# A change to a kernel

A Trainium2 kernel in raw Bass for eight cores. Each change is traced through the code before it is run; then its result is given, and at the end why.

## The inputs

From the reference program:

~~~python
kernel_name = 'mk_audio_tower_d1_tok_audfeat512_r4_d1e34b'
~~~

The reference program's inputs, by name, type and shape, before any split over the cores:

~~~text
x: float32 [32, 256, 23]
L0_tok_W: float32 [128, 115]
L0_tok_b: float32 [128]
L0_tok_gamma: float32 [128]
L0_tok_beta: float32 [128]
L0_attn_W_dq: float32 [128, 64]
L0_attn_W_uq: float32 [64, 128]
L0_attn_W_qr: float32 [64, 16]
L0_attn_W_dkv: float32 [128, 85]
L0_attn_W_ukv: float32 [85, 256]
L0_attn_W_kr: float32 [128, 16]
L0_attn_W_o: float32 [128, 128]
L0_attn_q_ln_g: float32 [64]
L0_attn_q_ln_b: float32 [64]
L0_attn_kv_ln_g: float32 [85]
L0_attn_kv_ln_b: float32 [85]
L0_ffn_gw1: float32 [128, 64]
L0_ffn_gb1: float32 [64]
L0_ffn_gw2: float32 [64, 8]
L0_ffn_gb2: float32 [8]
L0_ffn_we1: float32 [8, 128, 256]
L0_ffn_be1: float32 [8, 256]
L0_ffn_we2: float32 [8, 256, 128]
L0_ffn_be2: float32 [8, 128]
~~~

## The kernel

This version passes the check below. Parts that the changes do not touch are left out, as marked.

~~~python
from contextlib import ExitStack
import numpy as np
import concourse.bass as bass
from concourse import mybir
F32 = mybir.dt.float32
F32R = mybir.dt.float32r
BF16 = mybir.dt.bfloat16
ALU = mybir.AluOpType
ACT = mybir.ActivationFunctionType
AX = mybir.AxisListType
CORES = 8
B_ALL, T_IN, D_IN = 32, 256, 23
B = B_ALL // CORES
CTX = 5
T = T_IN - (CTX - 1)
TILE = T // 2
K_IN = CTX * D_IN
K_PAD = 120
D = 128
N_TOK = B * T
CH = 2 * T
N_CH = N_TOK // CH
CONV_CH = B_ALL * T // CH
CT = CH // TILE
HEADS, DH, R = 8, 16, 2
DQ = DH + R
Q_PROJ, KV_PROJ = D // 2, 2 * D // 3
ROT = HEADS * R
EXPERTS, HID = 8, 256
EPS = 1e-5
SCALE = float(1.0 / np.sqrt(np.float32(DQ)))
STACK = 3 * DQ
SLOT = 64
PROJ_W = 3 * D + 4 * ROT
STAT_W = D + Q_PROJ + KV_PROJ + 1
FRAME_PARTS = (1, 1, 2, 3, 3, 3, 3)
RING = 3
FOLD = 10
W_PIECES = 8
UNITS = N_CH * EXPERTS
ACTS = 8
WIDE = 256
GROUPS = ((0, 1), (1, B))
WARM = (8, 5, 8, 3, 8, 11, 6, 8, 8, 4)
PREPARED = 10
PACK = (("wdq", D, Q_PROJ), ("wdkv", D, KV_PROJ + 1), ("wkr", D, 2 * ROT), ("wo_t", D, D), ("eye", 128, 128),
        ("centre", D, D), ("wq_raw", Q_PROJ, D + 2 * ROT), ("wk_raw", KV_PROJ, 2 * D), ("q_gb", Q_PROJ, 2),
        ("kv_gb", KV_PROJ, 2))
FFN_PACK = (("be1", D, 2 * EXPERTS), ("be2", D, EXPERTS), ("gw1", D, 64), ("gb1", 64, 1), ("gw2", 65, EXPERTS))
TOKEN_PACK = (("trig", TILE, 2 * 4 * ROT), ("rank", TILE, EXPERTS))
R_EXP, R_DIFF, R_END = 2, 13, 24
def width(pack):
    return sum(cols for _, _, cols in pack)
def columns(tile, pack):
    views, at = {}, 0
    for name, rows, cols in pack:
        views[name] = tile[0:rows, at:at + cols]
        at += cols
    return views
def wait(eng, sem, value):
    if value > 0:
        eng.wait_ge(sem, value)
def build(nc, A, out):
    ctx = ExitStack()
    with ctx:
        def sb(name, shape, dt=F32, where=ctx):
            return where.enter_context(nc.sbuf_tensor(name, shape, dt))
        def sem(name):
            return ctx.enter_context(nc.semaphore(name))
# ... lines 70 to 74 left out
        masks = sb("masks", [TILE, 5, TILE], BF16)
        bkv_wide = sb("bkv_wide", [KV_PROJ, TILE])
        idle = sb("idle", [128, 512], BF16)
        pick = sb("pick", [D, EXPERTS, D], F32R)
        be2_two = sb("be2_two", [D, D])
        be2_hi = sb("be2_hi", [D, D], F32R)
        be2_lo = sb("be2_lo", [D, D], F32R)
        vecs = sb("vecs", [D, 16])
        bn = sb("bn", [D, CONV_CH, 6])
        bn_mv = sb("bn_mv", [D, 2])
# ... lines 85 to 91 left out
        cell = sb("cell", [128, 2])
        held = sb("held", [1, 2])
        eye_r = sb("eye_r", [TILE, TILE], F32R)
# ... lines 95 to 110 left out
        xl = sb("xl", [D, N_TOK], F32R)
        rt = [sb(f"rt{i}", [TILE, CT, EXPERTS]) for i in range(6)]
        rs = sb("rs", [TILE, 6, CT])
        cat = sb("cat", [TILE, CT, D], F32R)
        comb_t = [sb(f"comb_t{c}", [D, CH], F32R) for c in range(N_CH)]
        st2 = sb("st2", [TILE, 4, CT])
        xn = sb("xn", [TILE, CT, D])
        gh = sb("gh", [65, CH])
        total = [sb(f"total{i}", [D, CH]) for i in range(N_CH)]
        x_tok = [sb(f"x_tok{i}", [TILE, 2, 2, HEADS, DQ]) for i in range(2)]
        rope = [sb(f"rope{i}", [TILE, 2, 2, 2, ROT]) for i in range(2)]
        stack_mem = [sb(f"stack{i}", [128, 8 * T + WIDE - T], F32R) for i in range(3)]
        stack = [x[:, 0:8 * T].rearrange("p (s j t) -> p s j t", s=2, j=4) for x in stack_mem]
        neg_max = [sb(f"neg_max{i}", [TILE, 2, 2, 4]) for i in range(2)]
        neg_max_t = [sb(f"neg_max_t{i}", [HEADS, T], F32R) for i in range(2)]
        sq2 = sb("sq2", [TILE, CT, D])
        wk_g = sb("wk_g", [KV_PROJ, 2 * D])
        with ExitStack() as raw_mem:
            w1_raw = sb("w1_raw", [D, EXPERTS * HID], where=raw_mem)
            pick_raw = sb("pick_raw", [2 * EXPERTS, EXPERTS, D], where=raw_mem)
            ones = sb("ones", [128, TILE], where=raw_mem)
            bq_wide = sb("bq_wide", [Q_PROJ, TILE], where=raw_mem)
            yq_t = sb("yq_t", [Q_PROJ, D], where=raw_mem)
            yk_t = sb("yk_t", [KV_PROJ, D], where=raw_mem)
            wq_g = sb("wq_g", [Q_PROJ, D + 2 * ROT], where=raw_mem)
        act_f = [sb(f"act_f{i}", [D, 2, CH]) for i in range(4)]
        with ExitStack() as conv_mem:
            def cb(name, shape, dt=F32):
                return sb(name, shape, dt, conv_mem)
# ... lines 140 to 151 left out
        o_rec = sb("o_rec", [TILE, 16, 1])
        o_tok = sb("o_tok", [TILE, 2, D])
        o_feat = sb("o_feat", [D, T])
        W, F, K = columns(pack, PACK), columns(ffn_pack, FFN_PACK), columns(token_pack, TOKEN_PACK)
        wdq, wdkv, wkr, wo_t, eye, centre = (W[n] for n in ("wdq", "wdkv", "wkr", "wo_t", "eye", "centre"))
        wq_raw, wk_raw, q_gb, kv_gb = (W[n] for n in ("wq_raw", "wk_raw", "q_gb", "kv_gb"))
        be1, be2, gw1, gb1, gw2 = (F[n] for n in ("be1", "be2", "gw1", "gb1", "gw2"))
# ... lines 159 to 162 left out
        ps = ctx.enter_context(nc.psum_tensor("ps", [128, 8, 512], F32))
        def bank(k, rows, cols, at=0):
            return ps[0:rows, k, at:at + cols]
        def spread_bank(n):
            return BC + (n % 2 if n > EXPERTS else 0)
        TR = 0
        Y = (0, 4, 0, 0)
        S, P, M0, M1 = 2, 4, 6, 7
        G = (0, 1)
        BC, UP = 0, 2
        def score_bank(b, k):
            return TR if (b, k) == (B - 1, 1) else S
        def score_t_bank(b, k):
            return S if (b, k) in ((B - 2, 2), (B - 1, 1)) else P
        DOWN = (6, 7)
        OUT = ((M0, 0), (M0, 0), (M1, 256), (M1, 256))
        (s_conv_in, s_pack, s_token, s_masks, s_ffn_in, s_pick, s_raw1, s_raw2, s_pool_c, s_idle, s_rowsum, s_wide, s_prepared, s_prep, s_fold, s_fold_hi,
         s_fold_lo, s_conv, s_relu, s_bn, s_normed, s_normed1, s_hs_hi, s_hs_lo, s_hs_lo1, s_stat, s_square, s_proj,
         s_scaled, s_x, s_pool, s_rope, s_slot_hi, s_slot_lo, s_tr, s_tr_act, s_tr_dve, s_score, s_max, s_mt, s_mt_out,
         s_m_dma0, s_m_dma1, s_st, s_exp, s_masked, s_v, s_pv, s_o_out, s_ot, s_rec, s_o_norm, s_nt, s_nt_out, s_wo,
         s_resid, s_cen, s_sq2, s_chain2, s_var2, s_pow, s_root, s_varis, s_xn, s_xt, s_xh, s_xl, s_gate, s_gh, s_logit, s_router, s_rexp,
         s_ct, s_ct_out, s_bc, s_up, s_gelu, s_down, s_weighed, s_total, s_out0, s_out1, s_wsplit,
         s_gsplit, s_picked, s_be2, s_cell, s_blank) = (sem(n) for n in (
            "s_conv_in s_pack s_token s_masks s_ffn_in s_pick s_raw1 s_raw2 s_pool_c s_idle s_rowsum s_wide s_prepared s_prep s_fold s_fold_hi "
            "s_fold_lo s_conv s_relu s_bn s_normed s_normed1 s_hs_hi s_hs_lo s_hs_lo1 s_stat s_square s_proj "
            "s_scaled s_x s_pool s_rope s_slot_hi s_slot_lo s_tr s_tr_act s_tr_dve s_score s_max s_mt s_mt_out "
            "s_m_dma0 s_m_dma1 s_st s_exp s_masked s_v s_pv s_o_out s_ot s_rec s_o_norm s_nt s_nt_out s_wo "
            "s_resid s_cen s_sq2 s_chain2 s_var2 s_pow s_root s_varis s_xn s_xt s_xh s_xl s_gate s_gh s_logit s_router s_rexp "
            "s_ct s_ct_out s_bc s_up s_gelu s_down s_weighed s_total s_out0 s_out1 s_wsplit "
            "s_gsplit s_picked s_be2 s_cell s_blank").split())
        s_frames = [sem(f"s_frames{k}") for k in range(len(FRAME_PARTS))]
        s_m_dma, s_out = (s_m_dma0, s_m_dma1), (s_out0, s_out1)
        def relu_out(c):
            return relu_own[:, c * CH:c * CH + CH] if c < N_CH else relu_other[c % RING][:, :]
        def group_tiles(g):
            return slice(2 * GROUPS[g][0], 2 * GROUPS[g][1])
        def group(x, g):
            return x[:, GROUPS[g][0] * T:GROUPS[g][1] * T]
        def chunk(x, c):
            return x[:, c * CH:c * CH + CH]
        block = ctx.enter_context(nc.Block())
        @block.sync
        def _(sp):
            at = 0
            for n, s_part_in in zip(FRAME_PARTS, s_frames):
                cols = slice(at * CH, (at + n) * CH)
                sp.dma_start(frames[:, cols], A["frames"][:, cols]).then_inc(s_part_in, 16)
                at += n
            sp.dma_start(pick_raw[:, :, :], A["pick"]).then_inc(s_pick, 16)
            sp.dma_start(token_pack[:, :], A["token_pack"]).then_inc(s_token, 16)
            sp.dma_start(masks[:, :, :], A["masks"]).then_inc(s_masks, 16)
            sp.dma_start(w1_raw[:, :], A["we1"]).then_inc(s_raw1, 16)
            sp.dma_start(w2[:, :], A["we2"]).then_inc(s_raw2, 16)
            sp.dma_start(ffn_pack[:, :], A["ffn_pack"]).then_inc(s_ffn_in, 16)
            for b in range(B):
                p = b % 2
                sp.wait_ge(s_mt_out, b + 1)
                for half in range(2):
                    row = SLOT * half + STACK
                    sp.dma_start(stack[b % 3][row:row + 1, 0, :, :].bitcast(F32),
                                 neg_max_t[p][4 * half:4 * half + 4, :].bitcast(F32)).then_inc(s_m_dma[p], 16)
            for c in range(N_CH):
                halves = 1 + c // (N_CH - 1)
                for k in range(halves):
                    cols = slice(k * CH // halves, (k + 1) * CH // halves)
                    sp.wait_ge(s_total, 1 + c + k)
                    sp.dma_start(chunk(out, c)[:, cols], total[c][:, cols]).then_inc(s_out[c], 16)
            for c in range(N_CH):
                sp.wait_ge(s_out[c], 16 * (1 + c // (N_CH - 1)))
        @block.gpsimd
        def _(pool):
            pool.memset(held[:, :], 0.0)
            pool.memset(cell[:, 0:1], 0.0).then_inc(s_cell, 1)
            pool.memset(cell[:, 1:2], 1.0).then_inc(s_cell, 1)
            pool.memset(ones[:, :], 1.0).then_inc(s_pool_c, 1)
            pool.wait_ge(s_pool_c, 1)
            pool.memset(gh[64:65, :], 1.0).then_inc(s_pool_c, 1)
            pool.wait_ge(s_pool_c, 2)
            pool.memset(half4[:, :], -0.5).then_inc(s_pool_c, 1)
            pool.wait_ge(s_cell, 2)
            pool.wait_ge(s_pool_c, 3)
            for b in range(2):
                for side in range(2):
# ... lines 246 to 252 left out
                def step(ins):
                    nonlocal done
                    done += 1
                    ins.then_inc(s_prepared, 1)
                    pool.wait_ge(s_prepared, done)
# ... lines 258 to 270 left out
            def split_weights(k):
                if k == 0:
                    pool.wait_ge(s_raw1, 16)
                n = EXPERTS * HID // W_PIECES
                cols = slice(k * n, k * n + n)
                pool.tensor_copy(w1_hi[:, cols], w1_raw[:, cols]).then_inc(s_wsplit, 1)
                pool.wait_ge(s_wsplit, 2 * k + 1)
                pool.tensor_tensor(w1_lo[:, cols], w1_raw[:, cols], w1_hi[:, cols].bitcast(F32), ALU.subtract)\
                    .then_inc(s_wsplit, 1)
            def rotate(b):
                q = b % 2
                pool.wait_ge(s_scaled, 2 * b + 2)
                ra = rope[q][:, :, :, :, :].rearrange("p t s a r -> p (t s a r)")
                pool.tensor_tensor(ra, ra, trig, ALU.mult).then_inc(s_pool, 1)
                pool.wait_ge(s_pool, b + 1)
                rr = rope[q][:, :, :, :, :].rearrange("p t s a (h r) -> p (t s) a h r", r=R)
                pool.tensor_tensor(x_tok[q][:, :, :, :, DH:].rearrange("p t s h r -> p (t s) h r"),
                                   rr[:, :, 0], rr[:, :, 1], ALU.add).then_inc(s_rope, 1)
            def causal(b, parts):
                p = b % 2
                for k in parts:
                    units, t = ((2, p1[p][:, :, :, :]), (4, p0[p][:, 0:2, :, 0:TILE]), (6, p0[p][:, 2:4, :, 0:TILE]))[k]
                    wait(pool, s_masked, 3 * b + k)
                    pool.wait_ge(s_exp, 6 * b + units)
                    pool.tensor_tensor(held[:, 0:1], held[:, 1:2], held[:, 1:2], ALU.mult)
                    v = t.rearrange("p a b q -> p (a b) q")
                    pool.affine_select(out=v, in_=v, compare_op=ALU.is_ge, fill=0.0, base=0,
                                       pattern=[[0, v.shape[1]], [1, TILE]], channel_multiplier=-1)\
                        .then_inc(s_masked, 1)
            def gate_power(c):
                pool.wait_ge(s_var2, c + 1)
                pool.tensor_tensor(st2[:, 1, :], st2[:, 3, :], half4[:, :], ALU.pow).then_inc(s_pow, 1)
# ... lines 303 to 311 left out
            split_weights(2)
            pool.wait_ge(s_token, 16)
            rotate(0)
            for k in range(3, 6):
                split_weights(k)
            rotate(1)
            for k in range(6, W_PIECES):
                split_weights(k)
            pool.wait_ge(s_ffn_in, 16)
            pool.tensor_copy(gw1_hi[:, :], gw1).then_inc(s_gsplit, 1)
            pool.wait_ge(s_gsplit, 1)
            pool.tensor_tensor(gw1_lo[:, :], gw1, gw1_hi[:, :].bitcast(F32), ALU.subtract).then_inc(s_gsplit, 1)
            pool.memset(be2_two[:, 2 * EXPERTS:], 0.0)
            pool.tensor_copy(be2_two[:, 0:2 * EXPERTS].rearrange("p (a e) -> p a e", a=2),
                             be2.rearrange("p (a e) -> p a e", a=1).to_broadcast([D, 2, EXPERTS])).then_inc(s_be2, 1)
            for i in range(1, B):
                if i >= 2:
                    causal(i - 2, (2,))
# ... lines 330 to 337 left out
        def _(act):
            act.dma_start(conv_in[:, :], A["conv_in"]).then_inc(s_conv_in, 16)
            act.dma_start(pack[:, :], A["pack"]).then_inc(s_pack, 16)
            act.wait_ge(s_cell, 2)
            act.activation(warm[:, 0:1], cell[0:TILE, 1:2], ACT.Sqrt)
            act.wait_ge(s_conv_in, 16)
            for c in range(CONV_CH):
                act.wait_ge(s_conv, c + 1)
# ... lines 346 to 365 left out
            def square(g):
                act.wait_ge(s_stat, g + 1)
                tiles = group_tiles(g)
                act.activation(squares[:, tiles, :], ps[0:TILE, tiles, 0:STAT_W], ACT.Square).then_inc(s_square, 1)
            def token_root(g):
                act.wait_ge(s_varis, g + 1)
                tiles = group_tiles(g)
                act.activation(sums[:, :, tiles], varis[:, :, tiles], ACT.Sqrt).then_inc(s_root, 1)
            def slots_high(b):
                x, sl = x_tok[b % 2], slots[b % 2]
                act.wait_ge(s_rope, b + 1)
                act.wait_ge(s_x, 4 * (b + 1))
                wait(act, s_tr, 4 * (b - 1))
                if b == 0:
                    act.wait_ge(s_pool_c, 3 + 4 + B)
                act.activation(sl[:, :, :, :, 0:DQ].rearrange("p t s h d -> p (t s h) d"),
                               x[:, :, :, :, :].rearrange("p t s h d -> p (t s h) d"), ACT.Identity)\
                    .then_inc(s_slot_hi, 1)
                for side in range(2):
                    at = DQ * (1 + side)
                    act.activation(sl[:, :, side, :, at:at + DQ], x[:, :, side, :, :], ACT.Identity)\
                        .then_inc(s_slot_hi, 1)
            def move_stack(b, k):
                act.wait_ge(s_tr, 4 * b + 2 * k + 1)
                wait(act, s_st, 6 * (b - 2))
                act.activation(stack[b % 3][:, 1 - k, :, 0:TILE],
                               bank(TR, 2 * SLOT, 4 * TILE).rearrange("p (a b) -> p a b", a=4), ACT.Identity)\
                    .then_inc(s_tr_act, 1)
            def max_out(b):
                act.wait_ge(s_mt, b + 1)
                wait(act, s_m_dma[b % 2], 32 * (b // 2))
                act.activation(neg_max_t[b % 2][:, :], bank(S, HEADS, T), ACT.Identity).then_inc(s_mt_out, 1)
            def exp(b, u):
                half, k = u % 2, u // 2
                act.wait_ge(s_st, 6 * b + u + 1)
                if u == 0:
                    wait(act, s_pv, b - 1)
                dst = p1[b % 2][:, :, half, :] if k == 0 else p0[b % 2][:, 2 * k - 2:2 * k, half, :]
                src = bank(score_t_bank(b, k) + half, TILE, 4 * TILE if k == 0 else 2 * WIDE)\
                    .rearrange("p (a b) -> p a b", a=4 if k == 0 else 2)[:, :, 0:TILE if k == 0 else T]
                act.activation(dst, src, ACT.Exp, scale=SCALE).then_inc(s_exp, 1)
            def values_out(b):
                act.wait_ge(s_pv, b + 1)
                wait(act, s_ot, b)
                act.activation(o_sb[:, :, :], bank(M0, D, 2 * T).rearrange("p (a b) -> p a b", a=2), ACT.Identity)\
                    .then_inc(s_o_out, 1)
            def feat_out(b):
                act.wait_ge(s_nt, b + 1)
                wait(act, s_wo, b)
                act.activation(o_feat[:, :], bank(M1, D, T), ACT.Identity).then_inc(s_nt_out, 1)
            def gate_square(c):
                act.wait_ge(s_cen, c + 1)
                act.activation(sq2[:, :, :], bank(G[c], TILE, 4 * D).rearrange("p (a b) -> p a b", a=4), ACT.Square,
                               scale=float(D ** -0.5)).then_inc(s_sq2, 1)
            def gate_high(c):
                act.wait_ge(s_xt, c + 1)
                act.activation(chunk(xh, c), bank(G[c], D, CH), ACT.Identity).then_inc(s_xh, 1)
            def gate_relu(c):
                act.wait_ge(s_gate, c + 1)
                wait(act, s_logit, c)
                act.activation(gh[0:64, :], bank(G[c], 64, CH), ACT.Relu, bias=gb1).then_inc(s_gh, 1)
            def router_exp(c):
                act.wait_ge(s_router, R_END * c + R_EXP)
                act.activation(rt[0][:, :, :], rt[1][:, :, :], ACT.Exp).then_inc(s_rexp, 1)
            def router_tanh(c):
                act.wait_ge(s_router, R_END * c + R_DIFF)
                act.activation(rs[:, 4, :], rs[:, 3, :], ACT.Tanh, scale=0.5).then_inc(s_rexp, 1)
            def combine_out(c):
                act.wait_ge(s_ct, c + 1)
                act.activation(comb_t[c][:, :], bank(G[c], D, CH), ACT.Identity).then_inc(s_ct_out, 1)
            square(0)
            token_root(0)
            slots_high(0)
            square(1)
            move_stack(0, 0)
            move_stack(0, 1)
            token_root(1)
            act.activation(warm[:, 1:2], cell[0:TILE, 0:1], ACT.Exp)
            act.wait_ge(s_pick, 16)
            act.wait_ge(s_blank, 1)
            for i in range(B - 1):
                slots_high(i + 1)
                if i >= 2:
                    values_out(i - 2)
                if i == 0:
                    act.activation(pick[0:2 * EXPERTS, :, :], pick_raw[:, :, :], ACT.Identity).then_inc(s_picked, 1)
                if i >= 1:
                    exp(i - 1, 0)
                    exp(i - 1, 1)
# ... lines 455 to 488 left out
            def gelu(n):
                e, p = n % EXPERTS, n % ACTS
                wait(act, s_down, n - ACTS + 1)
                for half in range(2):
                    act.wait_ge(s_up, 2 * n + half + 1)
                    act.activation(act_f[p][:, half, :], bank(UP + 2 * (n % 2) + half, D, CH), ACT.Gelu,
                                   bias=be1[:, 2 * e + half:2 * e + half + 1]).then_inc(s_gelu, 1)
# ... lines 496 to 518 left out
        def _(dve):
            V = nc.vector
            count = {}
            def link(ins, s=s_prep):
                count[s] = count.get(s, 0) + 1
                ins.then_inc(s, 1)
                dve.wait_ge(s, count[s])
            def newton(v, r, w, s):
                link(V.tensor_tensor(w, r, r, ALU.mult), s)
                link(V.scalar_tensor_tensor(w, w, -0.5, v, op0=ALU.mult, op1=ALU.mult), s)
                link(V.scalar_tensor_tensor(r, w, 1.5, r, op0=ALU.add, op1=ALU.mult), s)
            V.memset(idle[:, :], 0.0).then_inc(s_idle, 1)
            dve.wait_ge(s_cell, 1)
            blank = cell[:, 0:1].rearrange("p (a b) -> p a b", a=1)
            V.tensor_copy(pick[:, :, :], blank.to_broadcast([D, EXPERTS, D])).then_inc(s_blank, 1)
            V.tensor_copy(cat[:, :, 2 * EXPERTS:], blank[0:TILE].to_broadcast([TILE, CT, D - 2 * EXPERTS]))\
                .then_inc(s_blank, 1)
            dve.wait_ge(s_cell, 1)
            for x in stack_mem:
                V.tensor_copy(x[:, 8 * T:], cell[:, 0:1].to_broadcast([128, WIDE - T])).then_inc(s_blank, 1)
            dve.wait_ge(s_pack, 16)
            V.tensor_reduce(vecs[:, 11:12], wdq, AX.X, ALU.add).then_inc(s_rowsum, 1)
            V.tensor_reduce(vecs[:, 13:14], wdkv[:, 0:KV_PROJ], AX.X, ALU.add).then_inc(s_rowsum, 1)
            for c in range(CONV_CH):
                dve.wait_ge(s_relu, c + 1)
                V.bn_stats(bn[:, c, :], relu_out(c)).then_inc(s_bn, 1)
                if c == FOLD + 1:
                    dve.wait_ge(s_fold, 1)
                    V.tensor_copy(yq_t[:, :], bank(6, Q_PROJ, D)).then_inc(s_fold_lo, 1)
                    V.tensor_copy(yk_t[:, :], bank(6, KV_PROJ, D, D)).then_inc(s_fold_lo, 1)
                if c == FOLD + 2:
                    V.tensor_copy(eye_r[:, :], eye[0:TILE, 0:TILE]).then_inc(s_fold_lo, 1)
            dve.wait_ge(s_bn, CONV_CH)
            link(V.bn_aggr(bn_mv[:, :], bn[:, :, :].rearrange("p a b -> p (a b)")))
            mean, var = bn_mv[:, 0:1], bn_mv[:, 1:2]
            v, r, w, gr, neg = (vecs[:, k:k + 1] for k in (3, 4, 5, 6, 7))
            V.tensor_scalar(v, var, EPS, None, ALU.add).then_inc(s_bn, 1)
            V.tensor_scalar(neg, mean, -1.0, None, ALU.mult).then_inc(s_prep, 1)
            count[s_prep] += 1
# ... lines 558 to 569 left out
            def token_sums(g):
                dve.wait_ge(s_square, g + 1)
                tiles = group_tiles(g)
                for k, (at, n) in enumerate(((0, D), (D, Q_PROJ), (D + Q_PROJ, KV_PROJ))):
                    V.tensor_reduce(sums[:, k, tiles], squares[:, tiles, at:at + n], AX.X, ALU.add).then_inc(s_prep, 1)
                count[s_prep] += 3
# ... lines 576 to 585 left out
            def token_rstd(g):
                dve.wait_ge(s_varis, g + 1)
                dve.wait_ge(s_root, g + 2)
                tiles = group_tiles(g)
                link(V.reciprocal(rstd[:, :, tiles], sums[:, :, tiles]))
                newton(varis[:, :, tiles], rstd[:, :, tiles], rwork[:, :, tiles], s_prep)
# ... lines 592 to 598 left out
                def per_token(k, shape):
                    return rstd[:, k, t0:t0 + 2].rearrange("p (t a) -> p t a", a=1).to_broadcast(shape)
# ... lines 601 to 618 left out
            def slots_low(b):
                dve.wait_ge(s_slot_hi, 3 * b + 1)
                for side in range(2):
                    at = DQ * (2 - side)
                    V.tensor_tensor(slots[b % 2][:, :, side, :, at:at + DQ], x_tok[b % 2][:, :, side, :, :],
                                    slots[b % 2][:, :, side, :, 0:DQ].bitcast(F32), ALU.subtract).then_inc(s_slot_lo, 1)
            def move_stack(b, k):
                dve.wait_ge(s_tr, 4 * b + 2 * k + 2)
                wait(dve, s_st, 6 * (b - 2))
                V.tensor_copy(stack[b % 3][:, 1 - k, :, TILE:],
                              bank(TR + 1, 2 * SLOT, 4 * TILE).rearrange("p (a b) -> p a b", a=4)).then_inc(s_tr_dve, 1)
            def neg_maximum(b, u):
                half, k = u % 2, u // 2
                dve.wait_ge(s_score, 6 * b + u + 1)
                if u == 0:
                    wait(dve, s_mt, b - 1)
                dst = neg_max[b % 2][:, 0, half, :] if k == 0 else neg_max[b % 2][:, 1, half, 2 * k - 2:2 * k]
                src = bank(score_bank(b, k) + half, TILE, 4 * TILE if k == 0 else 2 * WIDE)\
                    .rearrange("p (a b) -> p a b", a=4 if k == 0 else 2)[:, :, 0:TILE if k == 0 else T]
                V.tensor_reduce(dst, src, AX.X, ALU.max, negate=True).then_inc(s_max, 1)
            def normalise(b):
                dve.wait_ge(s_ot, b + 1)
                wait(dve, s_nt, b)
                o = bank(M1, TILE, 512).rearrange("p (a c) -> p a c", c=32)
                V.reciprocal(o_rec[:, :, :], o[:, :, DH:DH + 1]).then_inc(s_rec, 1)
                dve.wait_ge(s_rec, b + 1)
                V.tensor_tensor(o_tok[:, :, :].rearrange("p t (a d) -> p (t a) d", d=DH), o[:, :, 0:DH],
                                o_rec[:, :, :].to_broadcast([TILE, 16, DH]), ALU.mult).then_inc(s_o_norm, 1)
            def residual(b):
                dve.wait_ge(s_wo, b + 1)
                hb = h[:, b * T:(b + 1) * T]
                V.scalar_tensor_tensor(hb, bank(OUT[b][0], D, T, OUT[b][1]), o_bias[:, :], hb, op0=ALU.add, op1=ALU.add)\
                    .then_inc(s_resid, 1)
            def gate_var(c):
                dve.wait_ge(s_sq2, c + 1)
                V.tensor_reduce(st2[:, 0, :], sq2[:, :, :], AX.X, ALU.add).then_inc(s_chain2, 1)
                dve.wait_ge(s_chain2, 4 * c + 1)
                V.tensor_scalar(st2[:, 3, :], st2[:, 0, :], EPS, None, ALU.add).then_inc(s_var2, 1)
            def gate_rstd(c):
                r, w, v = (st2[:, k, :] for k in (1, 2, 3))
                dve.wait_ge(s_pow, c + 1)
                V.tensor_tensor(w, r, r, ALU.mult).then_inc(s_chain2, 1)
                dve.wait_ge(s_chain2, 4 * c + 2)
                V.scalar_tensor_tensor(w, w, -0.5, v, op0=ALU.mult, op1=ALU.mult).then_inc(s_chain2, 1)
                dve.wait_ge(s_chain2, 4 * c + 3)
                V.scalar_tensor_tensor(r, w, 1.5, r, op0=ALU.add, op1=ALU.mult).then_inc(s_chain2, 1)
            def gate_norm(c):
                dve.wait_ge(s_chain2, 4 * c + 4)
                wait(dve, s_xt, c)
                V.tensor_tensor(xn[:, :, :], bank(G[c], TILE, 4 * D).rearrange("p (a b) -> p a b", a=4),
                                st2[:, 1, :].rearrange("p (a b) -> p a b", b=1).to_broadcast([TILE, CT, D]),
                                ALU.mult).then_inc(s_xn, 1)
            def gate_low(c):
                dve.wait_ge(s_xh, c + 1)
                V.tensor_tensor(chunk(xl, c), bank(G[c], D, CH), chunk(xh, c).bitcast(F32), ALU.subtract)\
                    .then_inc(s_xl, 1)
            def router(c, ops):
# ... lines 676 to 680 left out
                def over(v):
                    return v.rearrange("p (t a) -> p t a", a=1).to_broadcast(shape)
                def first_largest(k, v, top, sel, tmp):
                    if k == 1:
                        return V.tensor_tensor(sel, v, over(top), ALU.is_equal)
                    if k == 2:
                        return V.tensor_tensor(sel, sel, ranks, ALU.mult)
                    if k == 3:
                        return V.tensor_reduce(tmp, sel, AX.X, ALU.max)
                    return V.tensor_tensor(sel, sel, over(tmp), ALU.is_equal)
                for k in ops:
# ... lines 692 to 724 left out
                    elif k == 20:
                        op = V.tensor_tensor(t[1], t[5], over(r[2]), ALU.mult)
                    elif k == 21:
                        op = V.tensor_tensor(t[2], t[0], t[1], ALU.add)
                    elif k == 22:
                        wait(dve, s_ct, c)
                        op = V.tensor_copy(cat[:, :, 0:EXPERTS], t[2])
                    elif k == 23:
                        op = V.tensor_tensor(cat[:, :, EXPERTS:2 * EXPERTS], t[2], cat[:, :, 0:EXPERTS].bitcast(F32), ALU.subtract)
                    op.then_inc(s_router, 1)
            V.tensor_scalar(group(h, 0), group(relu_own, 0), vecs[:, 8:9], vecs[:, 9:10], ALU.mult, ALU.add)\
                .then_inc(s_normed, 1)
            dve.wait_ge(s_normed, 1)
            dve.wait_ge(s_hs_hi, 1)
            V.tensor_tensor(group(hs_lo, 0), group(h, 0), group(hs_hi, 0).bitcast(F32), ALU.subtract)\
                .then_inc(s_hs_lo, 1)
            dve.wait_ge(s_fold_hi, 2)
            dve.wait_ge(s_fold, 4)
            V.tensor_tensor(proj_lo[:, :], bank(5, D, PROJ_W), proj_hi[:, :].bitcast(F32), ALU.subtract)\
                .then_inc(s_fold_lo, 1)
# ... lines 745 to 756 left out
            for i in range(B - 1):
# ... lines 758 to 762 left out
                neg_maximum(i, 3)
                if i == 1:
                    dve.wait_ge(s_fold, 5)
                    V.tensor_copy(be2_hi[:, :], bank(M0, D, D, 304)).then_inc(s_be2, 1)
                    dve.wait_ge(s_be2, 2)
                    V.tensor_tensor(be2_lo[:, :], bank(M0, D, D, 304), be2_hi[:, :].bitcast(F32), ALU.subtract)\
                        .then_inc(s_be2, 1)
                    V.tensor_copy(o_bias[:, :], bank(M0, D, 1, 300)).then_inc(s_fold_lo, 1)
                    dve.wait_ge(s_fold_lo, 8)
                move_stack(i + 1, 0)
# ... lines 773 to 794 left out
            def weigh(n):
                p = n % ACTS
                dve.wait_ge(s_gelu, 2 * n + 2)
                dve.wait_ge(s_bc, n + 1)
                share = bank(spread_bank(n), D, CH).rearrange("p (a b) -> p a b", a=1).to_broadcast([D, 2, CH])
                V.tensor_tensor(act_f[p][:, :, :], act_f[p][:, :, :], share, ALU.mult).then_inc(s_weighed, 1)
            def finish(c):
                halves = 1 + c // (N_CH - 1)
                dve.wait_ge(s_resid, B)
                dve.wait_ge(s_down, EXPERTS * (c + 1))
                for k in range(halves):
                    cols = slice(k * CH // halves, (k + 1) * CH // halves)
                    V.tensor_tensor(total[c][:, cols], bank(DOWN[c], D, CH)[:, cols], chunk(h, c)[:, cols], ALU.add)\
                        .then_inc(s_total, 1)
            router(0, range(R_EXP, R_END))
            normalise(z)
# ... lines 811 to 830 left out
        def _(pe):
            mm = nc.tensor.matmul
            def three(dst, w_hi, w_lo, x_hi, x_lo, first=True, last=True):
                mm(dst, w_hi, x_hi, start=first, stop=False)
                mm(dst, w_hi, x_lo, start=False, stop=False)
                return mm(dst, w_lo, x_hi, start=False, stop=last)
# ... lines 837 to 852 left out
            def keep_warm(n, k):
                for _ in range(n):
                    mm(bank(k, 128, 512), idle[:, 0:128], idle[:, :], start=True, stop=True)
# ... lines 856 to 870 left out
            def stat(g):
                pe.wait_ge((s_hs_lo, s_hs_lo1)[g], 1)
                pe.wait_ge(s_fold_lo, 4 if g == 0 else 7)
                tiles = group_tiles(g)
                for j in range(tiles.start, tiles.stop):
                    t = slice(j * TILE, (j + 1) * TILE)
                    last = three(bank(j, TILE, STAT_W), hs_hi[:, t], hs_lo[:, t], stat_hi[:, :], stat_lo[:, :])
                last.then_inc(s_stat, 1)
# ... lines 879 to 901 left out
            def wide(b, half, side, m):
                at = (4 * side + m) * T
                return stack_mem[b % 3][SLOT * half:SLOT * half + SLOT, at:at + WIDE]
# ... lines 905 to 957 left out
            def max_t(b):
                pe.wait_ge(s_max, 6 * b + 6)
                for t in range(2):
                    last = nc.tensor.transpose(bank(S, HEADS, TILE, t * TILE),
                                               neg_max[b % 2][:, t, :, :].rearrange("p a b -> p (a b)"),
                                               eye[0:TILE, 0:TILE])
                last.then_inc(s_mt, 1)
# ... lines 965 to 980 left out
            def values_t(b):
                wait(pe, s_resid if b and OUT[b - 1][0] == M1 else s_nt_out, b)
                pe.wait_ge(s_o_out, b + 1)
                for t in range(2):
                    for g in range(2):
                        last = nc.tensor.transpose(bank(M1, TILE, D, (2 * t + g) * D),
                                                   o_sb[:, g, t * TILE:t * TILE + TILE], eye)
                last.then_inc(s_ot, 1)
            def normed_t(b):
                pe.wait_ge(s_o_norm, b + 1)
                for t in range(2):
                    last = nc.tensor.transpose(bank(M1, D, TILE, t * TILE), o_tok[:, t, :], eye[0:TILE, 0:TILE])
                last.then_inc(s_nt, 1)
            def output(b):
                pe.wait_ge(s_nt_out, b + 1)
                mm(bank(OUT[b][0], D, T, OUT[b][1]), wo_t, o_feat[:, :], start=True, stop=True).then_inc(s_wo, 1)
            def gate_centre(c):
                pe.wait_ge(s_resid, 2 * c + 2)
                if c == 0:
                    pe.wait_ge(s_max, 6 * B - 2)
                for j in range(CT):
                    t = slice(c * CH + j * TILE, c * CH + (j + 1) * TILE)
                    last = mm(bank(G[c], TILE, D, j * D), h[:, t], centre, start=True, stop=True)
                last.then_inc(s_cen, 1)
            def gate_t(c):
                pe.wait_ge(s_xn, c + 1)
                for j in range(CT):
                    last = nc.tensor.transpose(bank(G[c], D, TILE, j * TILE), xn[:, j, :], eye[0:TILE, 0:TILE])
                last.then_inc(s_xt, 1)
            def gate(c):
                pe.wait_ge(s_xl, c + 1)
                if c == 0:
                    pe.wait_ge(s_gsplit, 2)
                three(bank(G[c], 64, CH), gw1_hi[:, :], gw1_lo[:, :], chunk(xh, c), chunk(xl, c)).then_inc(s_gate, 1)
            def logits(c):
                pe.wait_ge(s_gh, c + 1)
                for j in range(CT):
                    last = mm(bank(G[c], TILE, EXPERTS, EXPERTS * j), gh[:, j * TILE:j * TILE + TILE], gw2,
                              start=True, stop=True)
                last.then_inc(s_logit, 1)
            def combine_t(c):
                pe.wait_ge(s_router, R_END * (c + 1))
                for j in range(CT):
                    last = mm(bank(G[c], D, TILE, j * TILE), cat[:, j, :], eye_r[:, :], start=True, stop=True)
                last.then_inc(s_ct, 1)
            def up(n):
                c, e = divmod(n, EXPERTS)
                if n < 2:
                    pe.wait_ge(s_exp, 6 * B - 2 + 2 * n)
                    pe.wait_ge(s_wsplit, 2 * W_PIECES)
                for half in range(2):
                    wait(pe, s_gelu, 2 * (n - 2) + half + 1)
                    cols = slice(e * HID + half * D, e * HID + half * D + D)
                    three(bank(UP + 2 * (n % 2) + half, D, CH), w1_hi[:, cols], w1_lo[:, cols],
                          chunk(xh, c), chunk(xl, c)).then_inc(s_up, 1)
            def spread(n):
                c, e = divmod(n, EXPERTS)
                pe.wait_ge(s_ct_out, c + 1)
                if n == 0:
                    pe.wait_ge(s_picked, 1)
                wait(pe, s_weighed, n - 1 if n > EXPERTS else n)
                mm(bank(spread_bank(n), D, CH), pick[:, e, :], comb_t[c][:, :], start=True, stop=True).then_inc(s_bc, 1)
            def bias(c):
                pe.wait_ge(s_be2, 3)
                pe.wait_ge(s_ct_out, c + 1)
                pe.wait_ge(*((s_o_out, B), (s_resid, B))[c])
                mm(bank(DOWN[c], D, CH), be2_hi[:, :], comb_t[c][:, :], start=True, stop=False)
                mm(bank(DOWN[c], D, CH), be2_lo[:, :], comb_t[c][:, :], start=False, stop=False)
            def down(n):
                c, e = divmod(n, EXPERTS)
                pe.wait_ge(s_raw2, 16)
                pe.wait_ge(s_weighed, n + 1)
                for half in range(2):
                    cols = slice(e * HID + half * D, e * HID + half * D + D)
                    last = mm(bank(DOWN[c], D, CH), w2[:, cols], act_f[n % ACTS][:, half, :], start=False,
                              stop=e == EXPERTS - 1 and half == 1)
                last.then_inc(s_down, 1)
            pe.wait_ge(s_relu, CONV_CH)
            stat(0)
# ... lines 1060 to 1136 left out
            combine_t(0)
            normed_t(z)
            up(4)
            spread(0)
            output(z)
            bias(0)
            up(5)
            spread(1)
            gate_centre(1)
            down(0)
            up(6)
            spread(2)
            down(1)
            gate_t(1)
            up(7)
            spread(3)
            gate(1)
            down(2)
            logits(1)
            for n in range(3, UNITS):
                if n + 5 < UNITS:
                    up(n + 5)
                if n == 6:
                    combine_t(1)
                if n + 1 < UNITS:
                    spread(n + 1)
                if n == EXPERTS:
                    bias(1)
                down(n)
def packed(pack, arrays):
    rows = max(r for _, r, _ in pack)
    rows = 128 if rows > TILE else rows
    return np.concatenate([np.pad(arrays[n], ((0, rows - arrays[n].shape[0]), (0, cols - arrays[n].shape[1])))
                           for n, _, cols in pack], 1)
def kernel(**inputs):
# ... lines 1172 to 1211 left out
    aps = {n[3:-5]: nc.dram_tensor(n, v.shape, mybir.dt.from_np(v.dtype), kind="ExternalInput").ap()
           for n, v in per_core[0].items()}
    out = nc.dram_tensor("out_dram", (D, N_TOK), F32, kind="ExternalOutput").ap()
# ... lines 1215 to 1218 left out
~~~

## The check

Each version is built for the chip and then run in the instruction-level simulator with its race detector on. The run must end, and the outputs must be finite and agree with the reference within bounds. A version can fail by a data race, a semaphore race, a deadlock, NaN or inf, wrong values, a read of memory that it has not written, or a refusal by the build. The simulator fills memory that was never written with NaN and refuses most reads of bytes that still belong to an earlier tile. The race detector takes semaphore waits and drains, with what follows from them, as order. Queue order serves between TensorE's matmuls and transposes, except in the row-tile case below; on another engine it does not order a compute instruction's write after an earlier compute instruction's read, whatever the distance. It also counts as data races, when nothing orders them, two engines on one PSUM bank and 32-partition quadrant, reads included; two matmuls from different row tiles of one tiling mode into one bank and quadrant; and two Pool instructions in which different Q7 cores both read or both write the same 16 partitions, the cores being counted from each operand's start partition. A wait on an engine's compute instruction covers its earlier compute instructions. Most reads of SBUF or PSUM bytes last written under another tensor's name are refused, padding included.

## Change 1, to the kernel above

~~~diff
--- before.py
+++ after.py
@@ -48,7 +48,7 @@
         ("kv_gb", KV_PROJ, 2))
 FFN_PACK = (("be1", D, 2 * EXPERTS), ("be2", D, EXPERTS), ("gw1", D, 64), ("gb1", 64, 1), ("gw2", 65, EXPERTS))
 TOKEN_PACK = (("trig", TILE, 2 * 4 * ROT), ("rank", TILE, EXPERTS))
-R_EXP, R_DIFF, R_END = 2, 13, 24
+R_EXP, R_DIFF, R_END = 2, 13, 22
 def width(pack):
     return sum(cols for _, _, cols in pack)
 def columns(tile, pack):
@@ -75,10 +75,8 @@
         masks = sb("masks", [TILE, 5, TILE], BF16)
         bkv_wide = sb("bkv_wide", [KV_PROJ, TILE])
         idle = sb("idle", [128, 512], BF16)
-        pick = sb("pick", [D, EXPERTS, D], F32R)
         be2_two = sb("be2_two", [D, D])
-        be2_hi = sb("be2_hi", [D, D], F32R)
-        be2_lo = sb("be2_lo", [D, D], F32R)
+        be2_rows = sb("be2_rows", [D, D])
         vecs = sb("vecs", [D, 16])
         bn = sb("bn", [D, CONV_CH, 6])
         bn_mv = sb("bn_mv", [D, 2])
@@ -111,15 +109,18 @@
         xl = sb("xl", [D, N_TOK], F32R)
         rt = [sb(f"rt{i}", [TILE, CT, EXPERTS]) for i in range(6)]
         rs = sb("rs", [TILE, 6, CT])
-        cat = sb("cat", [TILE, CT, D], F32R)
-        comb_t = [sb(f"comb_t{c}", [D, CH], F32R) for c in range(N_CH)]
+        comb = sb("comb", [TILE, CT, EXPERTS])
+        comb_t = [sb(f"comb_t{c}", [D, CH]) for c in range(N_CH)]
         st2 = sb("st2", [TILE, 4, CT])
         xn = sb("xn", [TILE, CT, D])
         gh = sb("gh", [65, CH])
         total = [sb(f"total{i}", [D, CH]) for i in range(N_CH)]
         x_tok = [sb(f"x_tok{i}", [TILE, 2, 2, HEADS, DQ]) for i in range(2)]
         rope = [sb(f"rope{i}", [TILE, 2, 2, 2, ROT]) for i in range(2)]
-        stack_mem = [sb(f"stack{i}", [128, 8 * T + WIDE - T], F32R) for i in range(3)]
+        with ExitStack() as pair_mem:
+            stack_mem = [sb(f"stack{i}", [128, 8 * T + WIDE - T], F32R, where=pair_mem) for i in range(2)]
+        share1 = sb("share1", [D, 2 * (8 * T + WIDE - T) + 4])
+        stack_mem.append(sb("stack2", [128, 8 * T + WIDE - T], F32R))
         stack = [x[:, 0:8 * T].rearrange("p (s j t) -> p s j t", s=2, j=4) for x in stack_mem]
         neg_max = [sb(f"neg_max{i}", [TILE, 2, 2, 4]) for i in range(2)]
         neg_max_t = [sb(f"neg_max_t{i}", [HEADS, T], F32R) for i in range(2)]
@@ -127,7 +128,6 @@
         wk_g = sb("wk_g", [KV_PROJ, 2 * D])
         with ExitStack() as raw_mem:
             w1_raw = sb("w1_raw", [D, EXPERTS * HID], where=raw_mem)
-            pick_raw = sb("pick_raw", [2 * EXPERTS, EXPERTS, D], where=raw_mem)
             ones = sb("ones", [128, TILE], where=raw_mem)
             bq_wide = sb("bq_wide", [Q_PROJ, TILE], where=raw_mem)
             yq_t = sb("yq_t", [Q_PROJ, D], where=raw_mem)
@@ -152,6 +152,8 @@
         o_rec = sb("o_rec", [TILE, 16, 1])
         o_tok = sb("o_tok", [TILE, 2, D])
         o_feat = sb("o_feat", [D, T])
+        share0 = sb("share0", [D, EXPERTS * CH])
+        share = [x[:, 0:EXPERTS * CH].rearrange("p (e t) -> p e t", e=EXPERTS) for x in (share0, share1)]
         W, F, K = columns(pack, PACK), columns(ffn_pack, FFN_PACK), columns(token_pack, TOKEN_PACK)
         wdq, wdkv, wkr, wo_t, eye, centre = (W[n] for n in ("wdq", "wdkv", "wkr", "wo_t", "eye", "centre"))
         wq_raw, wk_raw, q_gb, kv_gb = (W[n] for n in ("wq_raw", "wk_raw", "q_gb", "kv_gb"))
@@ -163,34 +165,33 @@
         ps = ctx.enter_context(nc.psum_tensor("ps", [128, 8, 512], F32))
         def bank(k, rows, cols, at=0):
             return ps[0:rows, k, at:at + cols]
-        def spread_bank(n):
-            return BC + (n % 2 if n > EXPERTS else 0)
         TR = 0
         Y = (0, 4, 0, 0)
         S, P, M0, M1 = 2, 4, 6, 7
         G = (0, 1)
-        BC, UP = 0, 2
+        UP = 2
         def score_bank(b, k):
             return TR if (b, k) == (B - 1, 1) else S
         def score_t_bank(b, k):
             return S if (b, k) in ((B - 2, 2), (B - 1, 1)) else P
         DOWN = (6, 7)
         OUT = ((M0, 0), (M0, 0), (M1, 256), (M1, 256))
-        (s_conv_in, s_pack, s_token, s_masks, s_ffn_in, s_pick, s_raw1, s_raw2, s_pool_c, s_idle, s_rowsum, s_wide, s_prepared, s_prep, s_fold, s_fold_hi,
+        (s_conv_in, s_pack, s_token, s_masks, s_ffn_in, s_raw1, s_raw2, s_pool_c, s_idle, s_rowsum, s_wide, s_prepared, s_prep, s_fold, s_fold_hi,
          s_fold_lo, s_conv, s_relu, s_bn, s_normed, s_normed1, s_hs_hi, s_hs_lo, s_hs_lo1, s_stat, s_square, s_proj,
          s_scaled, s_x, s_pool, s_rope, s_slot_hi, s_slot_lo, s_tr, s_tr_act, s_tr_dve, s_score, s_max, s_mt, s_mt_out,
          s_m_dma0, s_m_dma1, s_st, s_exp, s_masked, s_v, s_pv, s_o_out, s_ot, s_rec, s_o_norm, s_nt, s_nt_out, s_wo,
          s_resid, s_cen, s_sq2, s_chain2, s_var2, s_pow, s_root, s_varis, s_xn, s_xt, s_xh, s_xl, s_gate, s_gh, s_logit, s_router, s_rexp,
-         s_ct, s_ct_out, s_bc, s_up, s_gelu, s_down, s_weighed, s_total, s_out0, s_out1, s_wsplit,
-         s_gsplit, s_picked, s_be2, s_cell, s_blank) = (sem(n) for n in (
-            "s_conv_in s_pack s_token s_masks s_ffn_in s_pick s_raw1 s_raw2 s_pool_c s_idle s_rowsum s_wide s_prepared s_prep s_fold s_fold_hi "
+         s_ct, s_ct_out, s_up, s_gelu, s_down, s_weighed, s_total, s_out0, s_out1, s_wsplit,
+         s_gsplit, s_be2, s_cell, s_blank) = (sem(n) for n in (
+            "s_conv_in s_pack s_token s_masks s_ffn_in s_raw1 s_raw2 s_pool_c s_idle s_rowsum s_wide s_prepared s_prep s_fold s_fold_hi "
             "s_fold_lo s_conv s_relu s_bn s_normed s_normed1 s_hs_hi s_hs_lo s_hs_lo1 s_stat s_square s_proj "
             "s_scaled s_x s_pool s_rope s_slot_hi s_slot_lo s_tr s_tr_act s_tr_dve s_score s_max s_mt s_mt_out "
             "s_m_dma0 s_m_dma1 s_st s_exp s_masked s_v s_pv s_o_out s_ot s_rec s_o_norm s_nt s_nt_out s_wo "
             "s_resid s_cen s_sq2 s_chain2 s_var2 s_pow s_root s_varis s_xn s_xt s_xh s_xl s_gate s_gh s_logit s_router s_rexp "
-            "s_ct s_ct_out s_bc s_up s_gelu s_down s_weighed s_total s_out0 s_out1 s_wsplit "
-            "s_gsplit s_picked s_be2 s_cell s_blank").split())
+            "s_ct s_ct_out s_up s_gelu s_down s_weighed s_total s_out0 s_out1 s_wsplit "
+            "s_gsplit s_be2 s_cell s_blank").split())
         s_frames = [sem(f"s_frames{k}") for k in range(len(FRAME_PARTS))]
+        s_share = [sem(f"s_share{n}") for n in range(UNITS)]
         s_m_dma, s_out = (s_m_dma0, s_m_dma1), (s_out0, s_out1)
         def relu_out(c):
             return relu_own[:, c * CH:c * CH + CH] if c < N_CH else relu_other[c % RING][:, :]
@@ -208,7 +209,6 @@
                 cols = slice(at * CH, (at + n) * CH)
                 sp.dma_start(frames[:, cols], A["frames"][:, cols]).then_inc(s_part_in, 16)
                 at += n
-            sp.dma_start(pick_raw[:, :, :], A["pick"]).then_inc(s_pick, 16)
             sp.dma_start(token_pack[:, :], A["token_pack"]).then_inc(s_token, 16)
             sp.dma_start(masks[:, :, :], A["masks"]).then_inc(s_masks, 16)
             sp.dma_start(w1_raw[:, :], A["we1"]).then_inc(s_raw1, 16)
@@ -221,6 +221,13 @@
                     row = SLOT * half + STACK
                     sp.dma_start(stack[b % 3][row:row + 1, 0, :, :].bitcast(F32),
                                  neg_max_t[p][4 * half:4 * half + 4, :].bitcast(F32)).then_inc(s_m_dma[p], 16)
+            def share_out(c):
+                sp.wait_ge(s_ct_out, c + 1)
+                for e in range(EXPERTS):
+                    row = comb_t[c][e:e + 1, :].rearrange("p (a t) -> p a t", a=1).to_broadcast([1, D, CH])
+                    sp.dma_start(share[c][:, e, :], row).then_inc(s_share[c * EXPERTS + e], 16)
+            for c in range(N_CH):
+                share_out(c)
             for c in range(N_CH):
                 halves = 1 + c // (N_CH - 1)
                 for k in range(halves):
@@ -321,9 +328,8 @@
             pool.tensor_copy(gw1_hi[:, :], gw1).then_inc(s_gsplit, 1)
             pool.wait_ge(s_gsplit, 1)
             pool.tensor_tensor(gw1_lo[:, :], gw1, gw1_hi[:, :].bitcast(F32), ALU.subtract).then_inc(s_gsplit, 1)
-            pool.memset(be2_two[:, 2 * EXPERTS:], 0.0)
-            pool.tensor_copy(be2_two[:, 0:2 * EXPERTS].rearrange("p (a e) -> p a e", a=2),
-                             be2.rearrange("p (a e) -> p a e", a=1).to_broadcast([D, 2, EXPERTS])).then_inc(s_be2, 1)
+            pool.memset(be2_two[:, EXPERTS:], 0.0)
+            pool.tensor_copy(be2_two[:, 0:EXPERTS], be2).then_inc(s_be2, 1)
             for i in range(1, B):
                 if i >= 2:
                     causal(i - 2, (2,))
@@ -432,7 +438,8 @@
                 act.activation(rs[:, 4, :], rs[:, 3, :], ACT.Tanh, scale=0.5).then_inc(s_rexp, 1)
             def combine_out(c):
                 act.wait_ge(s_ct, c + 1)
-                act.activation(comb_t[c][:, :], bank(G[c], D, CH), ACT.Identity).then_inc(s_ct_out, 1)
+                act.wait_ge(s_blank, c + 1)
+                act.activation(comb_t[c][0:EXPERTS, :], bank(G[c], EXPERTS, CH), ACT.Identity).then_inc(s_ct_out, 1)
             square(0)
             token_root(0)
             slots_high(0)
@@ -441,14 +448,10 @@
             move_stack(0, 1)
             token_root(1)
             act.activation(warm[:, 1:2], cell[0:TILE, 0:1], ACT.Exp)
-            act.wait_ge(s_pick, 16)
-            act.wait_ge(s_blank, 1)
             for i in range(B - 1):
                 slots_high(i + 1)
                 if i >= 2:
                     values_out(i - 2)
-                if i == 0:
-                    act.activation(pick[0:2 * EXPERTS, :, :], pick_raw[:, :, :], ACT.Identity).then_inc(s_picked, 1)
                 if i >= 1:
                     exp(i - 1, 0)
                     exp(i - 1, 1)
@@ -529,11 +532,8 @@
                 link(V.scalar_tensor_tensor(r, w, 1.5, r, op0=ALU.add, op1=ALU.mult), s)
             V.memset(idle[:, :], 0.0).then_inc(s_idle, 1)
             dve.wait_ge(s_cell, 1)
-            blank = cell[:, 0:1].rearrange("p (a b) -> p a b", a=1)
-            V.tensor_copy(pick[:, :, :], blank.to_broadcast([D, EXPERTS, D])).then_inc(s_blank, 1)
-            V.tensor_copy(cat[:, :, 2 * EXPERTS:], blank[0:TILE].to_broadcast([TILE, CT, D - 2 * EXPERTS]))\
-                .then_inc(s_blank, 1)
-            dve.wait_ge(s_cell, 1)
+            for c in range(N_CH):
+                V.memset(comb_t[c][:, :], 0.0).then_inc(s_blank, 1)
             for x in stack_mem:
                 V.tensor_copy(x[:, 8 * T:], cell[:, 0:1].to_broadcast([128, WIDE - T])).then_inc(s_blank, 1)
             dve.wait_ge(s_pack, 16)
@@ -725,12 +725,8 @@
                     elif k == 20:
                         op = V.tensor_tensor(t[1], t[5], over(r[2]), ALU.mult)
                     elif k == 21:
-                        op = V.tensor_tensor(t[2], t[0], t[1], ALU.add)
-                    elif k == 22:
                         wait(dve, s_ct, c)
-                        op = V.tensor_copy(cat[:, :, 0:EXPERTS], t[2])
-                    elif k == 23:
-                        op = V.tensor_tensor(cat[:, :, EXPERTS:2 * EXPERTS], t[2], cat[:, :, 0:EXPERTS].bitcast(F32), ALU.subtract)
+                        op = V.tensor_tensor(comb[:, :, :], t[0], t[1], ALU.add)
                     op.then_inc(s_router, 1)
             V.tensor_scalar(group(h, 0), group(relu_own, 0), vecs[:, 8:9], vecs[:, 9:10], ALU.mult, ALU.add)\
                 .then_inc(s_normed, 1)
@@ -763,10 +759,8 @@
                 neg_maximum(i, 3)
                 if i == 1:
                     dve.wait_ge(s_fold, 5)
-                    V.tensor_copy(be2_hi[:, :], bank(M0, D, D, 304)).then_inc(s_be2, 1)
+                    V.tensor_copy(be2_rows[:, :], bank(M0, D, D, 304)).then_inc(s_be2, 1)
                     dve.wait_ge(s_be2, 2)
-                    V.tensor_tensor(be2_lo[:, :], bank(M0, D, D, 304), be2_hi[:, :].bitcast(F32), ALU.subtract)\
-                        .then_inc(s_be2, 1)
                     V.tensor_copy(o_bias[:, :], bank(M0, D, 1, 300)).then_inc(s_fold_lo, 1)
                     dve.wait_ge(s_fold_lo, 8)
                 move_stack(i + 1, 0)
@@ -795,9 +789,10 @@
             def weigh(n):
                 p = n % ACTS
                 dve.wait_ge(s_gelu, 2 * n + 2)
-                dve.wait_ge(s_bc, n + 1)
-                share = bank(spread_bank(n), D, CH).rearrange("p (a b) -> p a b", a=1).to_broadcast([D, 2, CH])
-                V.tensor_tensor(act_f[p][:, :, :], act_f[p][:, :, :], share, ALU.mult).then_inc(s_weighed, 1)
+                c, e = divmod(n, EXPERTS)
+                dve.wait_ge(s_share[n], 16)
+                both = share[c][:, e, :].rearrange("p (a b) -> p a b", a=1).to_broadcast([D, 2, CH])
+                V.tensor_tensor(act_f[p][:, :, :], act_f[p][:, :, :], both, ALU.mult).then_inc(s_weighed, 1)
             def finish(c):
                 halves = 1 + c // (N_CH - 1)
                 dve.wait_ge(s_resid, B)
@@ -1021,7 +1016,7 @@
             def combine_t(c):
                 pe.wait_ge(s_router, R_END * (c + 1))
                 for j in range(CT):
-                    last = mm(bank(G[c], D, TILE, j * TILE), cat[:, j, :], eye_r[:, :], start=True, stop=True)
+                    last = nc.tensor.transpose(bank(G[c], EXPERTS, TILE, j * TILE), comb[:, j, :], eye[0:TILE, 0:TILE])
                 last.then_inc(s_ct, 1)
             def up(n):
                 c, e = divmod(n, EXPERTS)
@@ -1033,19 +1028,11 @@
                     cols = slice(e * HID + half * D, e * HID + half * D + D)
                     three(bank(UP + 2 * (n % 2) + half, D, CH), w1_hi[:, cols], w1_lo[:, cols],
                           chunk(xh, c), chunk(xl, c)).then_inc(s_up, 1)
-            def spread(n):
-                c, e = divmod(n, EXPERTS)
-                pe.wait_ge(s_ct_out, c + 1)
-                if n == 0:
-                    pe.wait_ge(s_picked, 1)
-                wait(pe, s_weighed, n - 1 if n > EXPERTS else n)
-                mm(bank(spread_bank(n), D, CH), pick[:, e, :], comb_t[c][:, :], start=True, stop=True).then_inc(s_bc, 1)
             def bias(c):
-                pe.wait_ge(s_be2, 3)
+                pe.wait_ge(s_be2, 2)
                 pe.wait_ge(s_ct_out, c + 1)
                 pe.wait_ge(*((s_o_out, B), (s_resid, B))[c])
-                mm(bank(DOWN[c], D, CH), be2_hi[:, :], comb_t[c][:, :], start=True, stop=False)
-                mm(bank(DOWN[c], D, CH), be2_lo[:, :], comb_t[c][:, :], start=False, stop=False)
+                mm(bank(DOWN[c], D, CH), be2_rows[:, :], comb_t[c][:, :], start=True, stop=False)
             def down(n):
                 c, e = divmod(n, EXPERTS)
                 pe.wait_ge(s_raw2, 16)
@@ -1137,19 +1124,15 @@
             combine_t(0)
             normed_t(z)
             up(4)
-            spread(0)
             output(z)
             bias(0)
             up(5)
-            spread(1)
             gate_centre(1)
+            up(6)
             down(0)
-            up(6)
-            spread(2)
+            gate_t(1)
             down(1)
-            gate_t(1)
             up(7)
-            spread(3)
             gate(1)
             down(2)
             logits(1)
@@ -1158,8 +1141,6 @@
                     up(n + 5)
                 if n == 6:
                     combine_t(1)
-                if n + 1 < UNITS:
-                    spread(n + 1)
                 if n == EXPERTS:
                     bias(1)
                 down(n)
~~~

### Trace

1. Hunks in order.
   - `R_END` goes 24 → 22.
   - `pick`, `be2_hi`, `be2_lo` go; `be2_rows` [128,128] F32 comes.
   - `cat` becomes `comb` [126,4,8] F32; `comb_t` becomes F32.
   - `stack0` and `stack1` move into `pair_mem`; `share1` takes their bytes; `stack2` follows.
   - `pick_raw` goes; `share0` comes after `o_feat`; `share` views are made.
   - `spread_bank`, `BC`, `s_pick`, `s_bc`, `s_picked` go; 16 `s_share` semaphores come.
   - SP: `share_out(c)`. Pool: `be2_two` layout. ACT: `combine_out` writes 8 rows; the pick copy goes.
   - DVE: `comb_t` memsets, router ops 21 to 23, `be2_rows`, `weigh`.
   - PE: `combine_t` transposes; `spread` goes; `bias` is one matmul; the chunk-1 prologue is reordered.

2. `pair_mem` bytes. T=252, so one stack is 2016+4=2020 floats = 8080 B, padded to 8096. Two end at 16192, with live bytes up to 16176. `share1` is 2·2020+4=4044 floats = 16176 B, padded to 16192. Does `stack2` overlap the tail of `stack1`? It starts at 16192, so it does not. The view needs 8·504=4032 floats, fewer than 4044.

3. Are the stacks dead when `share1` is written? `sp.wait_ge(s_ct_out, 2)` follows `combine_out(1)`, then `combine_t(1)`, router(1), and the gate of chunk 1, whose `gate_centre(1)` waits `s_resid` 4. That needs `s_wo` 4, issued on PE after every attention matmul. The b=3 user of stack0 and the b=1 user of stack1 are both before it. The writers on ACT, DVE and SP feed those matmuls. All ordered.

4. Who writes share bytes under the share name? Trips e=0, 3 and 7 write `share[c][:, e, :]`, columns 0..503, 1512..2015 and 3528..4031, over all 128 partitions. `weigh(n)` reads exactly slice e after `s_share[n]` reaches 16. For n=0 this is slot 0 of `share0`, n=8 is slot 0 of `share1`, n=15 is slot 7 of `share1`. One DMA per semaphore, so no count is shared between transfers; the Trainium skill's DMA page takes the full 16 as landed data.

5. The DMA operands. The source is `comb_t[c][e:e+1, :]` as [1,1,504] broadcast to [1,128,504]: dim 0 is one partition, the later step is 0 inside that row. The destination is [128,504] with partitions in dim 0. The DMA page says a source may repeat; only a destination naming an element twice is trouble. Both sides are F32, so no cast on the SP queue. There are 128 rows over 16 engines, far below the 65,535 descriptor limit. Element counts agree, 64512 each. The leading 1 on one side only is the form the neg-max DMA already has, [1,4,252] from [4,252], with the sides exchanged.

6. `share0` sits after `o_feat`, on bytes that may have been conv memory. Its write needs `s_ct_out` 1, which needs `s_router` 22 and so the residuals of samples 0 and 1, well after conv and normalisation. The raw region shrinks to 8192+4·512+640=10880 B, still inside the four `act_f` tiles of 16128 B, so it does not reach conv memory. `act_f` is first written after `up(0)`, behind `s_wsplit` 16 and `s_exp` 22. Space: +16128 B for `share0`, −4096 (`pick`), −512, −1920 (`cat` to `comb`). The total cannot be formed, since lines 140 to 151 are left out.

7. `s_blank`. The old increments were pick, cat, three stacks = 5; the new are two `comb_t` memsets, three stacks = 5. Any unseen wait for 5 still means the stack pads are written. `combine_out(c)` waits c+1, so its 8-row write follows the memset of the same tensor. PE's `bias` reads all 128 rows: rows 8..127 come from the memset, ordered through ACT's wait and then `s_ct_out`. No NaN rows.

8. Router counts. Ops 0..21 give 22 increments. `R_EXP` 2 and `R_DIFF` 13 keep their positions. For c=1, ACT waits 24 and 35; combine waits 22 and 44. Op 21 writes `comb` after `wait(dve, s_ct, c)`: for c=1 the four transposes of chunk 0 have read it. The inner waits of `router` are left out; the printed range `range(R_EXP, R_END)` ends at k=21.

9. `combine_t`: `comb[:, j, :]` is [126,8], the output is [8,126] at columns 0,126,252,378 of bank G[c], ending at 504. F32 in, F32 identity, legal as the other F32 transposes are. Each may clear the bank's bits, but nothing accumulates there. ACT reads 8×504 after `s_ct`; all columns are written.

10. be2. Pool writes columns 8..127 as zero and 0..7 from be2, start partition 0 both times, disjoint. The fold matmul is in omitted code; its transposed product previously put the rows at 0..7 and copied them to 8..15, and now only at 0..7, matching the 8 non-zero rows of `comb_t`. `s_be2` runs Pool 1, DVE 2. DVE waits 2, its own copy; `bias` waits 2. The wait for 3 left with `be2_lo`. Is anything lost to F32R pairing? `be2_rows` and `comb_t` are both F32, so the pair matches and the product is no less exact. The lo half of the weights vanishes from both `comb` and the `bias` matmul together, so nothing is counted twice.

11. `weigh` now has two SBUF inputs, both at partition 0, so the different-quadrant hazard does not apply. It no longer touches banks 0/1, so it takes no part in a bank conflict there. `gate_centre(1)` on bank 1 waits `s_resid` 4; earlier readers of bank 1 were covered by `s_max` 22 in `gate_centre(0)`.

12. Does losing `spread`'s `s_weighed` waits free something? The `act_f` reuse is guarded by `s_down` in `gelu`; `down` keeps `s_weighed` n+1; `up` keeps `s_gelu`. `sq2` of chunk 1 is written after `s_cen` 2, behind `residual(3)`, which DVE runs after `gate_var(0)`.

13. Deadlock from the new order? `up(6)` before `down(0)` needs gelu(4), which needs no down (4−8+1 is negative). `gate_t(1)` before `down(1)` needs `gate_norm(1)`; weighs that may precede it on DVE need gelus and shares, and ups 0..6 are issued as before. Only gelu(8) onward needs a down. Before this change DVE could place at most `weigh(2)` ahead of `gate_norm(1)`, since `spread(3)` came after `gate_t(1)`; those weighs now need only `s_share` from `combine_out(0)`. At n=6 `combine_t(1)` follows down(5), unchanged. The DVE and ACT tail orders are left out, but the argument needs no more from them.

14. SP order: neg-max loop, `share_out(0)`, `share_out(1)`, outputs. `share_out(1)` waits only `s_ct_out` 2, which needs no output DMA and no `s_total`. No cycle. The input `pick` merely stays unused; the semaphore count stays under the 256 on the core, of which some are reserved.

15. Weighing. No printed line yields a fault. The riskiest new access is the `share1` DMA over `stack0`/`stack1`, closed by `sp.wait_ge(s_ct_out, c + 1)` through `pe.wait_ge(s_resid, 2 * c + 2)`. What remains open is the unseen space total and the omitted fold lines. The forecast is that the version passes.

Verdict before the run: it passes the check (chance of passing: 83 in 100).

### Result

The version passed the check.

## Why change 1 passed

A near version failed with a semaphore race:

~~~text
SemaphoreRace: SP (I-92) increments semaphore 198:s_share6 from 16 to 32 and is not ordered after DVE (I-956)'s wait for it >= 16, which can be met by SP (I-83) (incremented it to 16) and also by this update: on hardware the wait may pass after either.
~~~

From that version to this one:

~~~diff
--- before.py
+++ after.py
@@ -192,5 +192,5 @@
             "s_gsplit s_be2 s_cell s_blank").split())
         s_frames = [sem(f"s_frames{k}") for k in range(len(FRAME_PARTS))]
-        s_share = [sem(f"s_share{e}") for e in range(EXPERTS)]
+        s_share = [sem(f"s_share{n}") for n in range(UNITS)]
         s_m_dma, s_out = (s_m_dma0, s_m_dma1), (s_out0, s_out1)
         def relu_out(c):
@@ -226,5 +226,5 @@
                 for e in range(EXPERTS):
                     row = comb_t[c][e:e + 1, :].rearrange("p (a t) -> p a t", a=1).to_broadcast([1, D, CH])
-                    sp.dma_start(share[c][:, e, :], row).then_inc(s_share[e], 16)
+                    sp.dma_start(share[c][:, e, :], row).then_inc(s_share[c * EXPERTS + e], 16)
             for c in range(N_CH):
                 share_out(c)
@@ -791,5 +791,5 @@
                 dve.wait_ge(s_gelu, 2 * n + 2)
                 c, e = divmod(n, EXPERTS)
-                dve.wait_ge(s_share[e], 16 * (c + 1))
+                dve.wait_ge(s_share[n], 16)
                 both = share[c][:, e, :].rearrange("p (a b) -> p a b", a=1).to_broadcast([D, 2, CH])
                 V.tensor_tensor(act_f[p][:, :, :], act_f[p][:, :, :], both, ALU.mult).then_inc(s_weighed, 1)
~~~

The easiest place to break was the completion count of the share DMAs. `share_out(1)` waits only on `sp.wait_ge(s_ct_out, c + 1)`, that is `s_ct_out` 2.

PE issues `combine_t(1)` at n == 6, after `down(5)`, whose `pe.wait_ge(s_weighed, n + 1)` covers `weigh(0)` to `weigh(5)` only. `combine_t(1)` also waits for `s_router` 44, and the place of `router(1)` among DVE's `weigh` calls is in left-out lines; the message shows that this does not cover `weigh(6)` either.

In the near version the chunk 1 DMA for e = 6 raised the same semaphore that `weigh(6)` waits on. The message says so: SP (I-92) takes `s_share6` from 16 to 32 and is not ordered after DVE (I-956)'s wait for >= 16. I-956 is the wait in `weigh(6)`, the only one on `s_share6` for 16; `weigh(14)` waits for 32. e = 7 likely had the same flaw (not run).

The passing version has 16 semaphores, `s_share{n}` for n in `range(UNITS)`. Each gets one DMA through `.then_inc(s_share[c * EXPERTS + e], 16)` and one wait, `dve.wait_ge(s_share[n], 16)`, so no second increment can meet it.

The deciding rule comes from the message. The Trainium skill's DMA page adds that two DMAs in flight on one semaphore can fill each other's count, so that a count of 16 on the shared semaphore then does not mean that the first one's data has landed.

The two DMAs do not overwrite each other, since the chunks write `share0` and `share1`; the fault is that the wait could be met by the wrong DMA's increments, before the slice in `share0` has fully landed.

On a chip. No chip run of this version is shown, and a pass in the simulator leaves that open.

The trace in hindsight. The forecast was right. Step 4 decided it with "One DMA per semaphore, so no count is shared between transfers", which is the property the near version lacked. Step 15 ranked the `share1` DMA over `stack0` and `stack1` as riskiest, while the near run shows that the count was the tight spot. Step 13 had the needed fact, that `combine_t(1)` follows `down(5)`, but did not use it for the semaphores. Steps 6, 10 and 12 leaned on left-out lines: the space total, the fold matmul that fills the be2 rows, and the place of `gate_var(0)`. The pass settles the first two for the check, and shows no race on `sq2`.

To carry over. When a matmul broadcast is replaced by DMAs that a queue issues ahead of their consumer, check for each semaphore whether a later DMA's increment is ordered after every earlier wait on it that does not count it, or after the increments which that wait counted; if neither holds, one semaphore per transfer keeps the count unambiguous.
